# A change to a kernel

A Trainium2 kernel in raw Bass. Each change is traced through the code before it is run; then its result is given, and at the end why.

## The kernel

This version passes the check below. Parts that the changes do not touch are left out, as marked.

~~~python
from collections import defaultdict
from contextlib import ExitStack
from itertools import chain
import numpy as np
import concourse.bass as bass
from concourse import mybir
F32 = mybir.dt.float32
BF16 = mybir.dt.bfloat16
FP16 = mybir.dt.float16
I32 = mybir.dt.int32
U32 = mybir.dt.uint32
ALU = mybir.AluOpType
ACT = mybir.ActivationFunctionType
AX = mybir.AxisListType
P = 128
B, S, D = 2, 128, 256
SKV = 2048
KD = D // P
KT = B * SKV // P
# ... lines 20 to 24 left out
E = 8
FF = 1024
# ... lines 27 to 31 left out
MX_TILES = 3 * D * FF // P // P
# ... lines 33 to 37 left out
UNITS = B * H0
# ... lines 39 to 45 left out
BLK = 512
NB = KT * P // BLK
CHUNK = 1024
NC = KT * P // CHUNK
# ... lines 50 to 52 left out
N_UP = 2.0 ** 24
DG, DW = 4, 32
PAIRS = H1 // DIL
OWN = S // DIL
SEMAPHORES = """
    x_in wqk_in0 wqk_in1 wvo_in0 wvo_in1 c_in0 c_in1 c_in2 c_in3 late_in0 late_in1 wkv_in bkv_in
    mx_in mix_in gate_in expert_in0 expert_in1 expert_in2 bias_in wq1_in bq1_in wp1_in bp1_in mask_in rows_in out_written
    constants ln_dve ln_pool ln_dve0 ln_dve1 ln_pool0 ln_pool1
    xnT_mm xnT_out q_mm q_copied qk_mm qk_hi qk_lo c_hi c_lo_dve c_lo_pool cT_mm cT_dve cT_act wkv_hi wkv_lo
    late_hi late_lo late_turned
    scores raw_max max exp e_hi e_lo hi_turned0 hi_turned1 lo_turned0 lo_turned1 pv inv_sum u_out uT uT_out oT oT_out
    head_out added
    kv k_biased v_biased v_abs k_steps k_rounded k_pool k_cut k_turned0 k_turned1 mx_steps mx_done mx_turned
# ... lines 66 to 72 stand in the diff
def steps(text):
    return {name: n + 1 for n, name in enumerate(text.split())}
CONSTANTS = steps("zeros ones minus_half ident ident16 ident_fp16")
V_SCALE_PE = steps("turned spread inverse")
# ... lines 77 to 83 stand in the diff
QU_PE = steps("xT q qT")
QU_ACT = steps("xT qT0 qT1 qT2 qT3")
# ... lines 86 to 92 stand in the diff
FF_PE = steps("aT g0 u0 g1 u1 g2 u2 g3 u3 mT0 mT1 out")
FF_ACT = steps("aT tanh0 tanh1 tanh2 tanh3 mT0 mT1")
MX = steps("amax power scale top bottom up expo units plus minus cut low")
LN = steps("cross")
LN_STEPS = 7
NORM = steps("mix mix_twice experts attend dilated feed")
NORM_STEPS = 4
MIX_AT = dict(norm=(18, 2), again=(18, 3), scaled=(19, 0), plus=(19, 1), xT=(19, 2), qkv0=(20, 0), qkv1=(20, 2),
# ... lines 101 to 107 stand in the diff
DIL_WOVEN = "apply xT own s0 s1 nat t0+den t1 t2 t3 pv"
FF_WOVEN = "apply units round aT g0 u0 g1 u1 g2 u2 g3 u3 mT0+units1 round1 mT1 down"
QU_AT = dict(norm=(27, 1), apply=(27, 2), xT=(28, 0), q=(28, 2), both=(28, 3), qT=(29, 1))
def spread(ap, dim, n):
    ap = ap.unsqueeze(dim)
    shape = list(ap.shape)
    shape[dim] = n
    return ap.broadcast_to(shape)
# ... lines 116 to 121 left out
    at, slot = {}, start
# ... lines 123 to 128 left out
class Side:
    def __init__(self, *stages):
        self.program = chain(*stages)
        self.slot = next(self.program, None)
    def upto(self, slot):
        while self.slot is not None and self.slot <= slot:
            self.slot = next(self.program, None)
    def rest(self):
        while self.slot is not None:
            self.slot = next(self.program, None)
class Room:
    def __init__(self, *places, shared=False):
        self.places = places
        self.parts = places[0].shape[-1] // D
# ... lines 143 to 145 left out
    def rounds(self, total):
        return [range(lo, min(lo + self.parts, total)) for lo in range(0, total, self.parts)]
class Tiles:
    def __init__(self, nc, stack):
# ... lines 150 to 156 left out
        self.minus_half = sb("minus_half", [P, 4])
        self.x_res = sb("x_res", [P, B, D])
        self.xn = sb("xn", [P, B, D])
        self.xnT = sb("xnT", [P, KD, B * P])
# ... lines 161 to 178 left out
        rest = first[:, MX_TILES * P:].bitcast(F32)
# ... lines 180 to 193 left out
        self.q_scale = sb("q_scale", [P, B, H1])
        self.q_inv = sb("q_inv", [P, B, H1])
        self.norms = sb("norms", [P, 2])
        self.inv_norm = sb("inv_norm", [P, 1])
        place, free = flat(self.cT[:, 0]), 0
        self.mix = {}
# ... lines 200 to 205 left out
    def bank(self, n, m=1):
        return self.psum[:, n * 512:(n + m) * 512]
# ... lines 208 to 252 left out
        self.top = sb("v_tops", [P, KD])
# ... lines 254 to 260 left out
        self.xm = sb("xm", [P, D])
        self.qkv = sb("qkv", [P, 3 * D])
        self.turned = sb("turned", [P, 2, D // 2])
# ... lines 264 to 269 left out
        self.bp1 = sb("bp1", [P, D])
# ... lines 271 to 277 left out
        self.tops = sb("tops", [P, UNITS, NB])
        self.least = sb("least", [P, UNITS])
        self.bias = sb("bias", [P, UNITS])
        self.sums = sb("sums1", [P, UNITS, NC])
        self.total = sb("total", [P, UNITS])
        self.y = flat(m.cT[:, 1]).rearrange("p (a k) -> p a k", a=2)
        self.yT = flat(m.c_nat[:, 1]).rearrange("p (a t q) -> p a t q", a=2, q=P)
# ... lines 285 to 296 left out
        self.top = sb("top", [P, PAIRS])
# ... lines 298 to 313 left out
def dve_layer_norm(dve, m, s, n, src, dst):
    base = LN_STEPS * (n - 1)
    for b in range(B):
        dve.bn_stats(m.stats[:, b, :], src[:, b, :]).then_inc(s["ln_dve"], 1)
    dve.wait_ge(s["ln_dve"], base + 2)
    for b in range(B):
        dve.bn_aggr(m.moments[:, b, :], m.stats[:, b, :]).then_inc(s["ln_dve"], 1)
    dve.wait_ge(s["ln_dve"], base + 4)
    dve.tensor_scalar(m.rstd[:, :], m.moments[:, :, 1], EPS, None, ALU.add).then_inc(s["ln_dve"], 1)
# ... lines 323 to 330 left out
    sem, base = s[f"ln_dve{b}"], NORM_STEPS * (n - 1)
# ... lines 332 to 336 left out
def pool_norm(pool, m, s, b, n):
    pool.wait_ge(s[f"ln_dve{b}"], NORM_STEPS * (n - 1) + 3)
    pool.tensor_tensor(m.rstd[:, b:b + 1], m.rstd[:, b:b + 1], m.minus_half[:, 0:1], ALU.pow).then_inc(
        s[f"ln_pool{b}"], 1)
# ... lines 341 to 344 left out
def pe_leave(pe, room, slot, sem, count):
    if room.shared:
        yield slot + 0.5
        pe.wait_ge(sem, count)
def pe_turn_batch(pe, m, src, ps):
    for k in range(KD):
        ins = pe.transpose(ps[:, k * P:(k + 1) * P], src[:, k * P:(k + 1) * P], m.ident[:, :])
# ... lines 352 to 354 left out
        ins = pe.matmul(ps, m.xnT[:, k, b * P:(b + 1) * P], w[:, k, :], start=k == 0, stop=k == KD - 1)
# ... lines 356 to 381 left out
    h, sem = u % H0, s[f"wqk_in{u % 2}"]
# ... lines 383 to 386 left out
    h, sem = u % H0, s[f"wvo_in{u % 2}"]
# ... lines 388 to 497 left out
    b, at = u // H0, u % 2
# ... lines 499 to 503 left out
        ins = pe.matmul(ps[:, 0:P], c.wq_h[:, at, k, :], m.xnT[:, k, b * P:(b + 1) * P], start=k == 0,
                        stop=k == KD - 1)
# ... lines 506 to 510 left out
        ins = pe.matmul(ps[:, (k + 1) * P:(k + 2) * P], c.wk_h[:, u % 2, k * P:(k + 1) * P], c.qT[:, :],
                        start=True, stop=True)
# ... lines 513 to 554 left out
def act_setup(act, m, c, d, s):
# ... lines 556 to 560 left out
    def turned(g):
# ... lines 562 to 579 left out
def dve_setup(dve, m, c, d, s):
# ... lines 581 to 585 left out
    def turned(g):
# ... lines 587 to 602 left out
def pe_cross(pe, m, c, d, g, s, side):
# ... lines 604 to 633 left out
    def attend(v, q):
# ... lines 635 to 697 left out
def act_cross(act, m, c, s, side):
    s_ps, o_ps, u_ps = m.bank(0, 4), m.bank(6), m.bank(7)[:, 0:D]
    for u in range(UNITS + 3):
# ... lines 701 to 734 left out
        if 0 <= v < UNITS:
# ... lines 736 to 739 left out
            act.mul(c.u_sb[:, :], u_ps, c.inv_sum[:, :]).then_inc(s["u_out"], 1)
        side.upto(4 * u + 3)
def dve_cross(dve, m, c, d, g, s, side):
# ... lines 743 to 749 left out
    for u in range(UNITS + 3):
# ... lines 751 to 753 left out
        if u < UNITS:
# ... lines 755 to 758 left out
            dve.tensor_reduce(limit, s_ps, AX.X, ALU.max, negate=True).then_inc(s["raw_max"], 1)
            dve.wait_ge(s["raw_max"], u + 1)
            dve.tensor_scalar(limit, limit, 1.0 / UP, float(np.log(E_UP)), ALU.mult, ALU.add).then_inc(s["max"], 1)
# ... lines 762 to 774 left out
        if w >= 0:
            dve.wait_ge(s["head_out"], w + 1)
            b = w // H0
            dve.tensor_tensor(m.x_res[:, b, :], m.x_res[:, b, :], o_ps[:, 0:D], ALU.add).then_inc(s["added"], 1)
# ... lines 779 to 792 left out
def dve_key_tile(dve, m, d, s, kt):
# ... lines 794 to 796 left out
    dve.scalar_tensor_tensor(v_tile, ps[:, D:2 * D], 1.0 / UP, d.bkv[:, D:2 * D], ALU.mult, ALU.add).then_inc(
# ... lines 798 to 800 left out
    dve.scalar_tensor_tensor(d.k_tmp[:, :], ps[:, 0:D], 1.0 / UP, d.bkv[:, 0:D], ALU.mult, ALU.add).then_inc(
        s["k_biased"], 1)
    dve.wait_ge(s["k_biased"], kt + 1)
    dve.tensor_reduce(d.k_amax[:, :], heads, AX.X, ALU.max, apply_absolute_value=True).then_inc(s["k_steps"], 1)
# ... lines 805 to 812 left out
    dve.tensor_tensor(heads, heads, spread(d.k_inv[:, :], 2, HD1), ALU.mult).then_inc(s["k_steps"], 1)
    dve.wait_ge(s["k_steps"], 4 * kt + 4)
    dve.tensor_scalar(d.k_int[:, kt % 2, :], d.k_tmp[:, :], ROUND, -ROUND, ALU.add, ALU.add).then_inc(
# ... lines 816 to 826 left out
def dve_slice_units(dve, g, s, n):
    base, sem = (len(MX) - 1) * n, s["mx_steps"]
# ... lines 829 to 834 left out
    dve.tensor_reduce(am, blocks, AX.X, ALU.max, apply_absolute_value=True).then_inc(sem, 1)
# ... lines 836 to 848 left out
    dve.scalar_tensor_tensor(tmp, tmp, ROUND / 2.0, spread(am, 2, MXB), ALU.mult, ALU.max).then_inc(sem, 1)
def dve_slice_round(dve, m, g, s, n):
    base, sem = (len(MX) - 1) * n, s["mx_steps"]
# ... lines 852 to 855 left out
    dve.tensor_tensor(src, src, g.tmp[:, :], ALU.add).then_inc(sem, 1)
    dve.wait_ge(sem, base + MX["plus"])
    dve.tensor_tensor(src, src, g.tmp[:, :], ALU.subtract).then_inc(sem, 1)
    dve.wait_ge(sem, base + MX["minus"])
    dve.tensor_tensor(blocks, blocks, spread(g.lim[:, 0, :], 2, MXB), ALU.min).then_inc(sem, 1)
    dve.wait_ge(sem, base + MX["cut"])
    dve.tensor_tensor(dst, blocks, spread(g.lim[:, 1, :], 2, MXB), ALU.max).then_inc(s["mx_done"], 1)
def dve_value_scales(dve, m, g, s, ps):
    top, sem = g.top[:, :], s["v_scale_dve"]
    dve.wait_ge(s["v_scale_pe"], V_SCALE_PE["turned"])
    dve.tensor_reduce(top, ps[:, 0:D].rearrange("p (k s) -> p k s", k=KD), AX.X, ALU.max).then_inc(sem, 1)
    dve.wait_ge(sem, V_SCALE_DVE["top"])
    dve.tensor_scalar(top, top, 1.0 / 127.0, 1e-8, ALU.mult, ALU.max).then_inc(sem, 1)
    dve.wait_ge(sem, V_SCALE_DVE["clamp"])
    dve.reciprocal(g.inverse[:, :], top).then_inc(sem, 1)
    dve.wait_ge(sem, V_SCALE_DVE["over"])
    for n, (part, unit) in enumerate(((top, N_UP), (g.inverse[:, :], 1.0 / N_UP))):
# ... lines 873 to 878 left out
    dve.tensor_copy(m.mix["v_inv"], ps[:, 0:D]).then_inc(sem, 1)
def dve_value_round(dve, m, s, n):
# ... lines 881 to 885 left out
    dve.tensor_tensor(m.v_int[:, tiles, :], m.v_raw[:, tiles, :], spread(m.mix["v_inv"], 1, 2), ALU.mult).then_inc(
        s["v_rounded"], 1)
def sp_ahead(sp, a, s, t):
    sp.wait_ge(s["added"], UNITS)
# ... lines 890 to 892 left out
    sp.dma_start(a.bp1[:, :], t["L1_xattn_bp"].partition_broadcast(P)).then_inc(s["bp1_in"], 16)
    sp.dma_start(a.mask[:, :], t["dil_mask"]).then_inc(s["mask_in"], 16)
    sp.dma_start(a.row_mask[:, :], t["dil_rows"]).then_inc(s["rows_in"], 16)
def dve_mix(dve, m, x, s, b, room, at):
    sem, w = s[f"mix_dve{b}"], m.mix
    x_b, n_b, m_b = m.x_res[:, b, :], m.xn[:, b, :], x.xm[:, :]
    yield at["norm"]
    dve.wait_ge(s["added"], (b + 1) * H0)
    dve_norm(dve, m, s, b, NORM["mix"], x_b)
    yield at["again"]
    dve_normed(dve, m, s, b, NORM["mix"], x_b, n_b)
    dve.wait_ge(s[f"ln_dve{b}"], NORM_STEPS * NORM["mix"])
# ... lines 905 to 956 stand in the diff
    pe.wait_ge(s["v_scale_dve"], V_SCALE_DVE["inverse"])
    if b > 0:
# ... lines 959 to 965 stand in the diff
        yield at[f"qkv{n}"]
# ... lines 967 to 980 stand in the diff
    yield from pe_leave(pe, room, at["yT"], s[f"mix_act{b}"], MIX_ACT["yT"])
    yield at["out"]
    pe.wait_ge(s[f"mix_act{b}"], MIX_ACT["yT"])
    pe_times(pe, m, b, w["W_out"], room[2][:, 0:D]).then_inc(sem, 1)
    yield from pe_leave(pe, room, at["out"], s[f"mix_dve{b}"], MIX_DVE["added"])
def act_latents(act, m, b, ps):
    return act.copy(m.xnT[:, :, b * P:(b + 1) * P], ps[:, 0:D].rearrange("p (k s) -> p k s", k=KD))
def act_mix(act, m, x, s, b, room, at):
    sem = s[f"mix_act{b}"]
    yield at["xT"]
    act.wait_ge(s[f"mix_pe{b}"], MIX_PE["xT"])
    if b == 0:
# ... lines 993 to 999 stand in the diff
        act.activation(flat(x.turned), x.qkv[:, (n + 1) * D:(n + 2) * D], ACT.Square,
# ... lines 1001 to 1007 stand in the diff
    yield at["norm"]
    dve.wait_ge(s[f"mix_dve{b}"], MIX_DVE["added"])
    dve_norm(dve, m, s, b, NORM["experts"], x_b)
    yield at["apply"]
    dve_normed(dve, m, s, b, NORM["experts"], x_b, m.xn[:, b, :])
    yield at["gate"]
    dve.wait_ge(pe_sem, EX_PE["gate"])
    dve.tensor_copy(m.logits[:, :], room[1][:, 0:E]).then_inc(sem, 1)
# ... lines 1016 to 1024 left out
    dve.tensor_scalar(m.first[:, :], m.second[:, :], 1.0, None, ALU.add).then_inc(sem, 1)
# ... lines 1026 to 1035 left out
    dve.tensor_tensor(m.coef[:, 0, :], m.coef[:, 0, :], m.coef[:, 1, :], ALU.add).then_inc(sem, 1)
    for n, parts in enumerate(room.rounds(E)):
        yield at[f"prod{n}"]
        for e in parts:
# ... lines 1040 to 1042 left out
            dve.scalar_tensor_tensor(x_b, ps, m.coef[:, 0, e:e + 1], x_b, ALU.mult, ALU.add).then_inc(sem, 1)
    yield at["bias"]
    dve.wait_ge(pe_sem, EX_PE["bias"])
    dve.wait_ge(sem, EX_DVE["a7"])
    dve.tensor_tensor(x_b, x_b, room[3 + len(room.rounds(E))][:, 0:D], ALU.add).then_inc(sem, 1)
def pe_experts(pe, m, s, b, room, at, expert_wT=None):
    sem, rounds, count = s[f"ex_pe{b}"], room.rounds(E), len(room.places)
    def wait_place(n):
        last = n - count
        if last == 0:
            pe.wait_ge(s[f"ex_act{b}"], EX_ACT["xT"])
        elif last == 1:
            pe.wait_ge(s[f"ex_dve{b}"], EX_DVE["logits"])
        elif 2 <= last < 2 + len(rounds):
            pe.wait_ge(s[f"ex_dve{b}"], EX_DVE["coef"] + rounds[last - 2].stop)
# ... lines 1058 to 1060 left out
    pe.wait_ge(s[f"ln_dve{b}"], NORM_STEPS * NORM["experts"])
    pe_turn_batch(pe, m, m.xn[:, b, :], room[0]).then_inc(sem, 1)
# ... lines 1063 to 1065 left out
    pe.wait_ge(s[f"ex_act{b}"], EX_ACT["xT"])
    pe_times(pe, m, b, m.gateT, room[1][:, 0:E]).then_inc(sem, 1)
    yield from pe_leave(pe, room, at["gate"], s[f"ex_dve{b}"], EX_DVE["logits"])
    for n, parts in enumerate(rounds):
        yield at[f"prod{n}"]
        wait_place(2 + n)
        if b == 0:
            pe.wait_ge(s[f"expert_in{parts.start // (E // 2)}"], 16)
# ... lines 1074 to 1077 left out
        pe_times(pe, m, b, w[:, :, lo * D:(lo + len(parts)) * D], room[2 + n][:, 0:len(parts) * D]).then_inc(
            sem, len(parts))
        yield from pe_leave(pe, room, at[f"prod{n}"], s[f"ex_dve{b}"], EX_DVE["coef"] + parts.stop)
    yield at["coefT"]
    wait_place(2 + len(rounds))
    pe.wait_ge(s[f"ex_dve{b}"], EX_DVE["coef"])
    pe.transpose(room[2 + len(rounds)][0:E, 0:P], m.coef[:, 0, :], m.ident[:, :]).then_inc(sem, 1)
    yield from pe_leave(pe, room, at["coefT"], s[f"ex_act{b}"], EX_ACT["coefT"])
    yield at["bias"]
    wait_place(3 + len(rounds))
    pe.wait_ge(s["bias_in"], 16)
    pe.wait_ge(s[f"ex_act{b}"], EX_ACT["coefT"])
    pe.matmul(room[3 + len(rounds)][:, 0:D], m.coefT[:, :], m.expert_b[:, :], start=True, stop=True).then_inc(sem, 1)
    yield from pe_leave(pe, room, at["bias"], s[f"ex_dve{b}"], EX_DVE["bias"])
def act_experts(act, m, s, b, room, at):
    sem = s[f"ex_act{b}"]
    yield at["xT"]
    act.wait_ge(s[f"ex_pe{b}"], EX_PE["xT"])
    act_latents(act, m, b, room[0]).then_inc(sem, 1)
# ... lines 1097 to 1101 left out
    act.copy(m.coefT[:, :], room[2 + len(room.rounds(E))][0:E, 0:P]).then_inc(sem, 1)
def dve_queries(dve, m, s, b, room, at):
    sem, n_b = s[f"qu_dve{b}"], m.xn[:, b, :]
    yield at["norm"]
    dve.wait_ge(s[f"ex_dve{b}"], EX_DVE["bias"])
# ... lines 1107 to 1112 left out
    dve.tensor_tensor(n_b, room[1][:, 0:D], m.bq1, ALU.add).then_inc(sem, 1)
    dve.wait_ge(sem, QU_DVE["biased"])
    dve.tensor_scalar(n_b, n_b, HD1 ** -0.5, None, ALU.mult).then_inc(sem, 1)
    heads = n_b.rearrange("p (h d) -> p h d", h=H1)
    qs, qi = m.q_scale[:, b, :], m.q_inv[:, b, :]
    dve.wait_ge(sem, QU_DVE["scaled"])
    dve.tensor_reduce(qs, heads, AX.X, ALU.max, apply_absolute_value=True).then_inc(sem, 1)
# ... lines 1120 to 1125 left out
    dve.tensor_tensor(heads, heads, spread(qi, 2, HD1), ALU.mult).then_inc(sem, 1)
# ... lines 1127 to 1129 left out
    for part in range(2):
        dve.tensor_scalar(m.q_both[:, b, :, part, :], heads, ROUND, -ROUND, ALU.add, ALU.add).then_inc(sem, 1)
def pe_queries(pe, m, s, b, room, at):
    sem = s[f"qu_pe{b}"]
    yield at["xT"]
    pe.wait_ge(s[f"ln_dve{b}"], NORM_STEPS * NORM["attend"])
    pe_turn_batch(pe, m, m.xn[:, b, :], room[0]).then_inc(sem, 1)
    yield from pe_leave(pe, room, at["xT"], s[f"qu_act{b}"], QU_ACT["xT"])
    yield at["q"]
    pe.wait_ge(s[f"qu_act{b}"], QU_ACT["xT"])
# ... lines 1140 to 1146 left out
        ins = pe.transpose(room[2].bitcast(FP16)[:, g * P:(g + 1) * P], q_all[:, g * P:(g + 1) * P],
                           m.ident_fp16[:, :])
    ins.then_inc(sem, 1)
    yield from pe_leave(pe, room, at["qT"], s[f"qu_act{b}"], QU_ACT["qT3"])
def act_queries(act, m, s, b, room, at):
    sem = s[f"qu_act{b}"]
    yield at["xT"]
    act.wait_ge(s[f"qu_pe{b}"], QU_PE["xT"])
    act_latents(act, m, b, room[0]).then_inc(sem, 1)
    yield at["qT"]
    act.wait_ge(s[f"qu_pe{b}"], QU_PE["qT"])
    act.wait_ge(s["q_zeros"], b + 1)
    for r in range(KG):
# ... lines 1160 to 1172 stand in the diff
def pe_attention(pe, m, x, s, side):
    def scores(u, ps, at):
        b, group, r = u // H1, u % H1 // KG, u % KG
        return pe.matmul(ps, m.qT[:, b, group, r, :], m.kT[:, group, at:at + BLK], start=True, stop=True)
    def first(n):
        if n % (NB * H1) == 0:
            pe.wait_ge(s[f"qu_act{n // (NB * H1)}"], QU_ACT["qT3"])
        if n > 2:
            pe.wait_ge(s["q_max"], n - 2)
        scores(n // NB, m.bank(n % 3), n % NB * BLK).then_inc(s["q_first"], 1)
    def second(u, q):
        if NC * u + q > 1:
            pe.wait_ge(s["q_exp"], NC * u + q - 1)
        for n in range(CHUNK // BLK):
            ins = scores(u, m.bank(3 + 2 * (q % 2) + n), q * CHUNK + n * BLK)
        ins.then_inc(s["q_second"], 1)
    def attend(z, half):
        b, h = z // H1, z % H1
        pe.wait_ge(s[f"q_turned{z % 2}{half}"], 16 * (z // 2 + 1))
        if z == H1 and half == 0:
            pe.wait_ge(s["at_dve0"], AT_DVE["over_sum"])
# ... lines 1194 to 1197 left out
        ins.then_inc(s["q_pv"], 1)
    pe.wait_ge(s["v_rounded"], KT // 2)
    ahead = NB + NB // 2
# ... lines 1201 to 1215 left out
def act_attention(act, m, x, s, side):
    for u in range(UNITS):
        b, h = u // H1, u % H1
        act.wait_ge(s["q_bias"], u + 1)
        for q in range(NC):
            act.wait_ge(s["q_second"], NC * u + q + 1)
            if u > 1 and q % 2 == 0:
                act.wait_ge(s[f"q_turned{u % 2}{q // 2}"], 16 * (u // 2))
            act.activation(x.y[:, u % 2, q * CHUNK:(q + 1) * CHUNK], m.bank(3 + 2 * (q % 2), 2), ACT.Exp,
                           bias=x.bias[:, u:u + 1], scale=m.q_scale[:, b, h:h + 1],
                           accum_out=x.sums[:, u, q:q + 1]).then_inc(s["q_exp"], 1)
            side.upto(NC * u + q)
def sp_attention(sp, x, s):
    for u in range(UNITS):
        for half in range(NH):
            sp.wait_ge(s["q_exp"], NC * u + 2 * half + 2)
            if u > 1:
                sp.wait_ge(s["q_pv"], NH * (u - 2) + half + 1)
            tiles = slice(half * KT // 2, (half + 1) * KT // 2)
            sp.dma_start_transpose(x.yT[:, u % 2, tiles, :],
                                   x.y[:, u % 2, half * HALF:(half + 1) * HALF]).then_inc(
# ... lines 1237 to 1263 stand in the diff
    dve.reciprocal(total, total).then_inc(sem, 1)
    dve.wait_ge(s["q_pv"], NH * H1 * (b + 1))
    dve.wait_ge(sem, AT_DVE["over_total"])
    dve.tensor_tensor(att.rearrange("p (h d) -> p h d", h=H1), m.bank(7)[:, 0:D].rearrange("p (h d) -> p h d", h=H1),
                      spread(total, 2, HD1), ALU.mult).then_inc(sem, 1)
    dve.wait_ge(sem, AT_DVE["over_sum"])
# ... lines 1270 to 1277 stand in the diff
    pe.wait_ge(s[f"at_dve{b}"], AT_DVE["by_scale"])
    pe_turn_batch(pe, m, x.att[:, b, :], room[0]).then_inc(sem, 1)
    yield from pe_leave(pe, room, at["yT"], s[f"at_act{b}"], AT_ACT["yT"])
    yield at["out"]
    pe.wait_ge(s[f"at_act{b}"], AT_ACT["yT"])
    pe.wait_ge(s["wp1_in"], 16)
    pe_times(pe, m, b, a.wp1, room[1][:, 0:D]).then_inc(sem, 1)
    yield from pe_leave(pe, room, at["out"], s[f"at_dve{b}"], AT_DVE["added"])
def act_output(act, m, s, b, room, at):
    yield at["yT"]
    act.wait_ge(s[f"at_pe{b}"], AT_PE["yT"])
    act_latents(act, m, b, room[0]).then_inc(s[f"at_act{b}"], 1)
def dve_dilated(dve, m, x, a, s, b, room, at):
    sem, x_b = s[f"dil_dve{b}"], m.x_res[:, b, :]
    yield at["norm"]
    dve.wait_ge(s[f"at_dve{b}"], AT_DVE["added"])
# ... lines 1294 to 1296 left out
    dve.wait_ge(s[f"ln_pool{b}"], NORM["dilated"])
# ... lines 1298 to 1300 left out
        ins = dve.tensor_scalar(x.mine.rearrange("p (n r d) -> p n r d", r=DIL, d=HD1)[:, :, r, :],
                                x_b.rearrange("p (n r d) -> p n r d", r=DIL, d=HD1)[:, :, r, :],
                                m.moments[:, b, 0:1], x.parity[:, r:r + 1], ALU.subtract, ALU.mult)
    ins.then_inc(s[f"ln_dve{b}"], 1)
    yield at["own"]
    dve.wait_ge(s[f"dil_act{b}"], DIL_ACT["xT"])
    tokens = x.mineT.rearrange("p k (n r) -> p k n r", r=DIL)
    dve.tensor_tensor(x.own[:, :, :], tokens[:, :, :, 0], tokens[:, :, :, 1], ALU.add).then_inc(sem, 1)
    for n in range(KD):
# ... lines 1310 to 1312 left out
        dve.scalar_tensor_tensor(x.sc[:, n * DG:(n + 1) * DG, :],
                                 room[1 + n][:, 0:DG * OWN].rearrange("p (a s) -> p a s", a=DG), HD1 ** -0.5,
                                 spread(a.mask[:, :], 1, DG), ALU.mult, ALU.add).then_inc(sem, 1)
    dve.wait_ge(sem, DIL_DVE["s1"])
    dve.tensor_reduce(x.top[:, :], x.sc[:, :, :], AX.X, ALU.max).then_inc(sem, 1)
    dve.wait_ge(sem, DIL_DVE["top"])
    dve.tensor_tensor(x.sc[:, :, :], x.sc[:, :, :], spread(x.top[:, :], 2, OWN), ALU.subtract).then_inc(sem, 1)
    yield at["den"]
    dve.wait_ge(s[f"dil_act{b}"], DIL_ACT["exp"])
    dve.tensor_reduce(x.den[:, :], x.sc[:, :, :], AX.X, ALU.add).then_inc(sem, 1)
# ... lines 1323 to 1330 left out
    dve.tensor_tensor(x.mine.rearrange("p (h d) -> p h d", h=H1),
                      room[8][:, 0:D].rearrange("p (h d) -> p h d", h=H1),
                      spread(x.share.rearrange("p n r -> p (n r)"), 2, HD1), ALU.mult).then_inc(sem, 1)
    dve.wait_ge(sem, DIL_DVE["over"])
    dve.tensor_tensor(x_b, x_b, x.mine[:, :], ALU.add).then_inc(sem, 1)
def pe_dilated(pe, m, x, s, b, room, at):
    sem = s[f"dil_pe{b}"]
    yield at["xT"]
    pe.wait_ge(s[f"ln_dve{b}"], NORM_STEPS * NORM["dilated"])
    pe_turn_batch(pe, m, x.mine, room[0]).then_inc(sem, 1)
    yield from pe_leave(pe, room, at["xT"], s[f"dil_act{b}"], DIL_ACT["xT"])
    for n in range(KD):
        yield at[f"s{n}"]
        pe.wait_ge(s[f"dil_pool{b}"], DG)
        pe.matmul(room[1 + n][:, 0:DG * OWN], x.mineT[:, n, :], flat(x.apart[:, n]), start=True, stop=True).then_inc(
# ... lines 1346 to 1350 left out
        ins = pe.transpose(room[3][0:OWN, k * P:(k + 1) * P], x.own[:, k, :], m.ident[:, :])
# ... lines 1352 to 1364 left out
        ins = pe.matmul(room[8][:, cols], x.scT[:, n, :], x.nat[:, cols], start=True, stop=True)
    ins.then_inc(sem, 1)
    yield from pe_leave(pe, room, at["pv"], s[f"dil_dve{b}"], DIL_DVE["over"])
def act_dilated(act, m, x, s, b, room, at):
    sem = s[f"dil_act{b}"]
    yield at["xT"]
    act.wait_ge(s[f"dil_pe{b}"], DIL_PE["xT"])
# ... lines 1372 to 1381 left out
def dve_block_units(dve, sem, at, src, tmp, amax, lim, largest, mantissa):
    c = ROUND * 2.0 ** -mantissa
    blocks, units = (z.rearrange("p (n m) -> p n m", m=MXB) for z in (src, tmp))
    dve.tensor_reduce(amax, blocks, AX.X, ALU.max, apply_absolute_value=True).then_inc(sem, 1)
# ... lines 1386 to 1395 left out
    dve.scalar_tensor_tensor(units, units, c, spread(amax, 2, MXB), ALU.mult, ALU.max).then_inc(sem, 1)
def dve_block_round(dve, sem, at, src, tmp, dst, lim):
    blocks, out = (z.rearrange("p (n m) -> p n m", m=MXB) for z in (src, dst))
    dve.wait_ge(sem, at + MX["units"])
    dve.tensor_tensor(src, src, tmp, ALU.add).then_inc(sem, 1)
    dve.wait_ge(sem, at + MX["plus"])
    dve.tensor_tensor(src, src, tmp, ALU.subtract).then_inc(sem, 1)
    dve.wait_ge(sem, at + MX["minus"])
    dve.tensor_tensor(blocks, blocks, spread(lim[0], 2, MXB), ALU.min).then_inc(sem, 1)
    dve.wait_ge(sem, at + MX["cut"])
    dve.tensor_tensor(out, blocks, spread(lim[1], 2, MXB), ALU.max).then_inc(sem, 1)
def dve_feed(dve, m, x, s, b, room, at):
    x_b, n_b, mid_sem = m.x_res[:, b, :], m.xn[:, b, :], s[f"ff_mid{b}"]
# ... lines 1409 to 1411 left out
    dve.wait_ge(s[f"dil_dve{b}"], DIL_DVE["added"])
# ... lines 1413 to 1415 left out
    dve.wait_ge(s[f"ln_dve{b}"], NORM_STEPS * NORM["feed"])
# ... lines 1417 to 1420 left out
    for n, parts in enumerate(room.rounds(FF // D)):
# ... lines 1422 to 1424 left out
        dve.wait_ge(s[f"ff_act{b}"], FF_ACT["aT"] + parts.stop)
        dve.scalar_tensor_tensor(mid, mid, 1.0, room[1 + 2 * n][:, 0:wide], ALU.add, ALU.mult).then_inc(
            mid_sem, len(parts))
# ... lines 1428 to 1430 left out
        dve.wait_ge(mid_sem, 2 * parts.start + len(parts))
        dve.wait_ge(s[f"ff_pe{b}"], FF_PE["aT"] + 2 * parts.stop)
        dve.scalar_tensor_tensor(mid, mid, 0.5, room[2 + 2 * n][:, 0:wide], ALU.mult, ALU.mult).then_inc(
            mid_sem, len(parts))
# ... lines 1435 to 1442 left out
    dve.tensor_tensor(x_b, x_b, room[3 + 2 * len(room.rounds(FF // D)) + 2][:, 0:D], ALU.add).then_inc(
# ... lines 1444 to 1455 left out
def pe_feed(pe, m, x, s, b, room, at):
    sem, rounds = s[f"ff_pe{b}"], room.rounds(FF // D)
# ... lines 1458 to 1462 left out
        ins = pe.transpose(room[0].bitcast(BF16)[:, k * P:(k + 1) * P], x.a_q[:, k * P:(k + 1) * P], m.ident16[:, :])
    ins.then_inc(sem, 1)
    yield from pe_leave(pe, room, at["aT"], s[f"ff_act{b}"], FF_ACT["aT"])
    for n, parts in enumerate(rounds):
        for i, name in enumerate("gu"):
# ... lines 1468 to 1473 left out
            ins.then_inc(sem, len(parts))
# ... lines 1475 to 1487 left out
        ins = pe.matmul(room[last + 2][:, 0:D], x.midT[:, f, :], x.w_outT[:, f, :, :], start=f == 0, stop=f == NF - 1)
    ins.then_inc(sem, 1)
    yield from pe_leave(pe, room, at["down"], s[f"written{b}"], 1)
def act_feed(act, m, x, s, b, room, at):
    sem, rounds = s[f"ff_act{b}"], room.rounds(FF // D)
    yield at["aT"]
    act.wait_ge(s[f"ff_pe{b}"], FF_PE["aT"])
    act.copy(flat(x.aT), room[0].bitcast(BF16)[:, 0:D]).then_inc(sem, 1)
    for n, parts in enumerate(rounds):
        yield at[f"g{n}"]
        act.wait_ge(s[f"ff_pe{b}"], FF_PE["aT"] + 2 * parts.start + len(parts))
        act.activation(x.mid[:, parts.start * D:parts.stop * D], room[1 + 2 * n][:, 0:len(parts) * D], ACT.Tanh,
                       scale=0.5).then_inc(sem, len(parts))
    for h in range(2):
        yield at[f"mT{h}"]
# ... lines 1503 to 1512 stand in the diff
    for j in range(DG):
# ... lines 1514 to 1519 stand in the diff
    with ExitStack() as stack:
        s = {n: stack.enter_context(nc.semaphore(n)) for n in SEMAPHORES.split()}
        m = Tiles(nc, stack)
        with ExitStack() as local:
            c = CrossTiles(nc, local, m)
            with ExitStack() as half:
                d = ContextTiles(nc, half)
            with ExitStack() as half:
                g = SliceTiles(nc, half)
                x = MixTiles(nc, half, 0)
            room = Room(m.bank(5))
            mix, experts, queries = slots(MIX_AT), slots(EX_AT), slots(QU_AT)
            sp_load(sp, m, c, d, s, t)
            pool_constants(pool, m, c, s)
            pe_setup(pe, m, c, s)
            act_setup(act, m, c, d, s)
            dve_setup(dve, m, c, d, s)
            pe_cross(pe, m, c, d, g, s, Side(pe_mix(pe, m, x, s, 0, room, mix), pe_experts(pe, m, s, 0, room, experts),
                                             pe_queries(pe, m, s, 0, room, queries)))
            act_cross(act, m, c, s, Side(act_mix(act, m, x, s, 0, room, mix), act_experts(act, m, s, 0, room, experts),
                                         act_queries(act, m, s, 0, room, queries)))
            dve_cross(dve, m, c, d, g, s, Side(dve_mix(dve, m, x, s, 0, room, mix),
# ... lines 1542 to 1548 stand in the diff
        with ExitStack() as local:
            x, y, z, w = MixTiles(nc, local, 1), AttentionTiles(nc, local, m), DilatedTiles(nc, local), \
                FeedTiles(nc, local, m)
            room = Room(m.bank(7)[:, D:2 * D], shared=True)
            mix = dict(norm=-5, again=-4, scaled=-3) | woven(MIX_WOVEN, 1)
            experts = dict(norm=mix["out"]) | woven(EX_WOVEN, mix["out"] + 1)
            queries = dict(norm=experts["bias"]) | woven(QU_WOVEN, experts["bias"] + 1)
# ... lines 1556 to 1564 stand in the diff
                pe_dilated(pe, m, z, s, 0, room, dilated), pe_feed(pe, m, w, s, 0, room, feed)))
            act_attention(act, m, y, s, Side(
                act_mix(act, m, x, s, 1, room, mix), act_experts(act, m, s, 1, room, experts),
                act_queries(act, m, s, 1, room, queries), act_output(act, m, s, 0, room, output),
                act_dilated(act, m, z, s, 0, room, dilated), act_feed(act, m, w, s, 0, room, feed)))
            dve_attention(dve, m, y, s, Side(
                dve_mix(dve, m, x, s, 1, room, mix), dve_experts(dve, m, s, 1, room, experts),
                dve_queries(dve, m, s, 1, room, queries), dve_output(dve, m, y, a, s, 0, room, output),
                dve_dilated(dve, m, z, a, s, 0, room, dilated), dve_feed(dve, m, w, s, 0, room, feed)))
            sp_attention(sp, y, s)
            room, anywhere = Room(*(m.bank(n) for n in range(8))), defaultdict(int)
            Side(pe_output(pe, m, y, a, s, 1, room, anywhere), pe_dilated(pe, m, z, s, 1, room, anywhere),
                 pe_feed(pe, m, w, s, 1, room, anywhere)).rest()
            Side(act_output(act, m, s, 1, room, anywhere), act_dilated(act, m, z, s, 1, room, anywhere),
# ... lines 1579 to 1584 stand in the diff
        sp.wait_ge(s["out_written"], 16 * B)
def constants():
    half = D // 2
    inv_freq = 1.0 / 10000.0 ** (np.arange(0, half, 2, dtype=np.float32) / half)
    angle = np.repeat(np.arange(S, dtype=np.float32)[:, None] * inv_freq[None, :].astype(np.float32), 2, axis=1)
    sign = np.where(np.arange(half) % 2, 1.0, -1.0)
    tok = np.arange(S)
    mask = np.where(tok[:, None] // SEG == tok[None, ::DIL] // SEG, 0.0, NEG)
    rows = np.stack([tok % DIL == r for r in range(DIL)], axis=1)
    return {"rot_cos": np.cos(angle).astype(np.float32), "rot_sin": (np.sin(angle) * sign).astype(np.float32),
# ... lines 1595 to 1619 left out
~~~

## The check

Each version is built for the chip and then run in the instruction-level simulator with its race detector on. The run must end, and the outputs must be finite and agree with the reference within bounds. A version can fail by a data race, a semaphore race, a deadlock, NaN or inf, wrong values, a read of memory that it has not written, or a refusal by the build. The simulator fills memory that was never written with NaN and refuses most reads of bytes that still belong to an earlier tile. The race detector takes semaphore waits and drains, with what follows from them, as order. Queue order serves between TensorE's matmuls and transposes, except in the row-tile case below; on another engine it does not order a compute instruction's write after an earlier compute instruction's read, whatever the distance. It also counts as data races, when nothing orders them, two engines on one PSUM bank and 32-partition quadrant, reads included; two matmuls from different row tiles of one tiling mode into one bank and quadrant; and two Pool instructions in which different Q7 cores both read or both write the same 16 partitions, the cores being counted from each operand's start partition. A wait on an engine's compute instruction covers its earlier compute instructions. Most reads of SBUF or PSUM bytes last written under another tensor's name are refused, padding included.

## Change 1, to the kernel above

~~~diff
--- before.py
+++ after.py
@@ -66,7 +66,7 @@
     v_scale_pe v_scale_dve v_rounded iota q_zeros
     mix_pe0 mix_act0 mix_dve0 mix_pool0 ex_pe0 ex_act0 ex_dve0 qu_pe0 qu_act0 qu_dve0
     mix_pe1 mix_act1 mix_dve1 mix_pool1 ex_pe1 ex_act1 ex_dve1 qu_pe1 qu_act1 qu_dve1
-    at_pe0 at_act0 at_dve0 at_pe1 at_act1 at_dve1 q_first q_max q_least q_bias q_second q_exp q_turned00 q_turned01 q_turned10 q_turned11 q_pv
+    at_pe0 at_act0 at_dve0 at_pool0 at_pe1 at_act1 at_dve1 at_pool1 q_first q_max q_steps q_bias q_second q_exp q_turned00 q_turned01 q_turned10 q_turned11 q_pv
     dil_pe0 dil_act0 dil_dve0 dil_pool0 apart ff_pe0 ff_act0 ff_dve0 ff_mid0 ff_half00 ff_half10 written0
     dil_pe1 dil_act1 dil_dve1 dil_pool1 ff_pe1 ff_act1 ff_dve1 ff_mid1 ff_half01 ff_half11 written1
 """
@@ -77,7 +77,8 @@
 V_SCALE_DVE = steps("top clamp over diag0 diag1 idiag0 idiag1 scale inverse")
 MIX_PE = steps("xT q k v a yT out")
 MIX_ACT = steps("xT k_norm v_norm yT")
-MIX_DVE = steps("gamma beta plus_norm plus_bias q k v turn0 turn1 cos rotated product norms unit a y added")
+MIX_DVE = steps("q k v y added")
+MIX_POOL = steps("gamma beta plus_norm plus_bias turn0 turn1 cos rotated product norms root unit")
 EX_PE = steps("xT gate prod0 prod1 prod2 prod3 prod4 prod5 prod6 prod7 coefT bias")
 EX_ACT = steps("xT exp coefT")
 EX_DVE = steps("logits best gap where where_f plus_one first second coef0 coef1 coef a0 a1 a2 a3 a4 a5 a6 a7 bias")
@@ -86,7 +87,7 @@
 QU_DVE = steps("biased scaled amax clamp inverse over up both0 both1")
 AT_PE = steps("yT out")
 AT_ACT = steps("yT")
-AT_DVE = steps("plus_bias total over_total over_sum by_scale added")
+AT_DVE = steps("total over_total over_sum by_scale added")
 DIL_PE = steps("xT s0 s1 nat t0 t1 t2 t3 pv")
 DIL_ACT = steps("xT nat exp t0 t1 t2 t3")
 DIL_DVE = steps("parity own s0 s1 top less den inv share over added")
@@ -101,7 +102,7 @@
               turn=(20, 3), squares=(21, 0), product=(21, 1), unit=(21, 2), a=(22, 0), yT=(22, 2), out=(23, 0))
 EX_AT = dict(norm=(23, 0), apply=(23, 1), xT=(23, 2), gate=(24, 0), gap=(24, 2), coef=(24, 2), prod0=(24, 3),
              prod1=(25, 1), prod2=(26, 1), prod3=(26, 3), coefT=(27, 0), bias=(27, 1))
-MIX_WOVEN = "xT+plus qkv0 qkv1 qkv2 turn squares product unit a yT out"
+MIX_WOVEN = "xT+plus qkv0 qkv1 qkv2 turn turning squares product unit united a yT out"
 EX_WOVEN = "apply xT gate gap coef+prod0 prod1 prod2 prod3 prod4 prod5 prod6 prod7 coefT bias"
 QU_WOVEN = "apply xT q both qT"
 OUT_WOVEN = "gather yT out"
@@ -905,52 +906,60 @@
     dve_norm(dve, m, s, b, NORM["mix_twice"], n_b)
     yield at["scaled"]
     dve_normed(dve, m, s, b, NORM["mix_twice"], n_b, m_b)
-    dve.wait_ge(s["mix_in"], 16 * 8)
-    dve.wait_ge(s[f"ln_dve{b}"], NORM_STEPS * NORM["mix_twice"])
-    dve.tensor_tensor(m_b, m_b, w["gamma"], ALU.mult).then_inc(sem, 1)
-    dve.wait_ge(sem, MIX_DVE["gamma"])
-    dve.tensor_tensor(m_b, m_b, w["beta"], ALU.add).then_inc(sem, 1)
-    yield at["plus"]
-    dve.tensor_tensor(x_b, x_b, n_b, ALU.add).then_inc(sem, 1)
-    dve.wait_ge(sem, MIX_DVE["plus_norm"])
-    dve.tensor_tensor(x_b, x_b, w["b_out"], ALU.add).then_inc(sem, 1)
     for n, parts in enumerate(room.rounds(3)):
         yield at[f"qkv{n}"]
         cols = slice(parts.start * D, parts.stop * D)
         dve.wait_ge(s[f"mix_pe{b}"], MIX_PE["xT"] + parts.stop)
         dve.tensor_tensor(x.qkv[:, cols], room[1 + n][:, 0:len(parts) * D], w["b_in"][:, cols], ALU.add).then_inc(
             sem, len(parts))
+    yield at["a"]
+    dve.wait_ge(s[f"mix_pe{b}"], MIX_PE["a"])
+    dve.wait_ge(sem, MIX_DVE["q"])
+    dve.scalar_tensor_tensor(m_b, room[0][:, 0:D], 1.0, x.qkv[:, 0:D], ALU.add, ALU.mult).then_inc(sem, 1)
+    yield at["out"]
+    dve.wait_ge(s[f"mix_pe{b}"], MIX_PE["out"])
+    dve.wait_ge(s[f"mix_pool{b}"], MIX_POOL["plus_bias"])
+    dve.tensor_tensor(x_b, x_b, room[2][:, 0:D], ALU.add).then_inc(sem, 1)
+def pool_mix(pool, m, x, s, b, at):
+    sem, w = s[f"mix_pool{b}"], m.mix
+    x_b, n_b, m_b = m.x_res[:, b, :], m.xn[:, b, :], x.xm[:, :]
+    yield at["norm"]
+    pool_norm(pool, m, s, b, NORM["mix"])
+    yield at["again"]
+    pool_norm(pool, m, s, b, NORM["mix_twice"])
+    yield at["scaled"]
+    pool.wait_ge(s["mix_in"], 16 * 8)
+    pool.wait_ge(s[f"ln_dve{b}"], NORM_STEPS * NORM["mix_twice"])
+    pool.tensor_tensor(m_b, m_b, w["gamma"], ALU.mult).then_inc(sem, 1)
+    pool.wait_ge(sem, MIX_POOL["gamma"])
+    pool.tensor_tensor(m_b, m_b, w["beta"], ALU.add).then_inc(sem, 1)
+    yield at["plus"]
+    pool.tensor_tensor(x_b, x_b, n_b, ALU.add).then_inc(sem, 1)
+    pool.wait_ge(sem, MIX_POOL["plus_norm"])
+    pool.tensor_tensor(x_b, x_b, w["b_out"], ALU.add).then_inc(sem, 1)
     yield at["turn"]
     kv_in = x.qkv[:, D:3 * D].rearrange("p (a n) -> p a n", a=2)[:, :, 0:D // 2]
     pairs = kv_in.rearrange("p a (n r) -> p a n r", r=2)
     turned = x.turned.rearrange("p a (n r) -> p a n r", r=2)
     sin = w["rot_sin"].rearrange("p (n r) -> p n r", r=2)
-    dve.wait_ge(sem, MIX_DVE["v"])
+    pool.wait_ge(s[f"mix_dve{b}"], MIX_DVE["v"])
     for r in range(2):
-        dve.tensor_tensor(turned[:, :, :, r], pairs[:, :, :, 1 - r], spread(sin[:, :, r], 1, 2), ALU.mult).then_inc(
+        pool.tensor_tensor(turned[:, :, :, r], pairs[:, :, :, 1 - r], spread(sin[:, :, r], 1, 2), ALU.mult).then_inc(
             sem, 1)
-    dve.wait_ge(sem, MIX_DVE["turn1"])
-    dve.tensor_tensor(kv_in, kv_in, spread(w["rot_cos"], 1, 2), ALU.mult).then_inc(sem, 1)
-    dve.wait_ge(sem, MIX_DVE["cos"])
-    dve.tensor_tensor(kv_in, kv_in, x.turned[:, :, :], ALU.add).then_inc(sem, 1)
+    pool.wait_ge(sem, MIX_POOL["turn1"])
+    pool.tensor_tensor(kv_in, kv_in, spread(w["rot_cos"], 1, 2), ALU.mult).then_inc(sem, 1)
+    pool.wait_ge(sem, MIX_POOL["cos"])
+    pool.tensor_tensor(kv_in, kv_in, x.turned[:, :, :], ALU.add).then_inc(sem, 1)
     yield at["product"]
     key, value = x.qkv[:, D:2 * D], x.qkv[:, 2 * D:3 * D]
-    dve.wait_ge(s[f"mix_act{b}"], MIX_ACT["v_norm"])
-    dve.wait_ge(sem, MIX_DVE["rotated"])
-    dve.tensor_tensor(key, key, value, ALU.mult).then_inc(sem, 1)
-    dve.tensor_tensor(m.inv_norm[:, :], m.norms[:, 0:1], m.norms[:, 1:2], ALU.mult).then_inc(sem, 1)
+    pool.wait_ge(s[f"mix_act{b}"], MIX_ACT["v_norm"])
+    pool.tensor_tensor(key, key, value, ALU.mult).then_inc(sem, 1)
+    pool.tensor_tensor(m.inv_norm[:, :], m.norms[:, 0:1], m.norms[:, 1:2], ALU.mult).then_inc(sem, 1)
+    pool.wait_ge(sem, MIX_POOL["norms"])
+    pool.tensor_tensor(m.inv_norm[:, :], m.inv_norm[:, :], m.minus_half[:, 0:1], ALU.pow).then_inc(sem, 1)
     yield at["unit"]
-    dve.wait_ge(s[f"mix_pool{b}"], 1)
-    dve.tensor_scalar(key, key, m.inv_norm[:, :], None, ALU.mult).then_inc(sem, 1)
-    yield at["a"]
-    dve.wait_ge(s[f"mix_pe{b}"], MIX_PE["a"])
-    dve.tensor_scalar(m_b, room[0][:, 0:D], 0.5, 0.5, ALU.mult, ALU.add).then_inc(sem, 1)
-    dve.wait_ge(sem, MIX_DVE["a"])
-    dve.tensor_tensor(m_b, m_b, x.qkv[:, 0:D], ALU.mult).then_inc(sem, 1)
-    yield at["out"]
-    dve.wait_ge(s[f"mix_pe{b}"], MIX_PE["out"])
-    dve.wait_ge(sem, MIX_DVE["plus_bias"])
-    dve.tensor_tensor(x_b, x_b, room[2][:, 0:D], ALU.add).then_inc(sem, 1)
+    pool.wait_ge(sem, MIX_POOL["root"])
+    pool.tensor_scalar(key, key, m.inv_norm[:, :], None, ALU.mult).then_inc(sem, 1)
 def pe_mix(pe, m, x, s, b, room, at):
     sem, w = s[f"mix_pe{b}"], m.mix
     yield at["xT"]
@@ -959,7 +968,7 @@
         pe.wait_ge(s["added"], UNITS)
         pe.wait_ge(s[f"qu_act{b - 1}"], QU_ACT["qT3"])
     pe.wait_ge(s["mix_in"], 16 * 8)
-    pe.wait_ge(s[f"mix_dve{b}"], MIX_DVE["beta"])
+    pe.wait_ge(s[f"mix_pool{b}"], MIX_POOL["beta"])
     pe_turn_batch(pe, m, x.xm, room[0]).then_inc(sem, 1)
     yield from pe_leave(pe, room, at["xT"], s[f"mix_act{b}"], MIX_ACT["xT"])
     for n, parts in enumerate(room.rounds(3)):
@@ -967,14 +976,14 @@
         if n == 0:
             pe.wait_ge(s[f"mix_act{b}"], MIX_ACT["xT"])
         if n >= len(room.places):
-            pe.wait_ge(s[f"mix_dve{b}"], MIX_DVE["plus_bias"] + room.rounds(3)[n - len(room.places)].stop)
+            pe.wait_ge(s[f"mix_dve{b}"], room.rounds(3)[n - len(room.places)].stop)
         cols = slice(parts.start * D, parts.stop * D)
         pe_times(pe, m, b, w["W_in"][:, :, cols], room[1 + n][:, 0:len(parts) * D]).then_inc(sem, len(parts))
-        yield from pe_leave(pe, room, at[f"qkv{n}"], s[f"mix_dve{b}"], MIX_DVE["plus_bias"] + parts.stop)
+        yield from pe_leave(pe, room, at[f"qkv{n}"], s[f"mix_dve{b}"], parts.stop)
     yield at["a"]
-    pe.wait_ge(s[f"mix_dve{b}"], MIX_DVE["unit"])
+    pe.wait_ge(s[f"mix_pool{b}"], MIX_POOL["unit"])
     pe.matmul(room[0][:, 0:D], m.ones[:, :], x.qkv[:, D:2 * D], start=True, stop=True).then_inc(sem, 1)
-    yield from pe_leave(pe, room, at["a"], s[f"mix_dve{b}"], MIX_DVE["a"])
+    yield from pe_leave(pe, room, at["a"], s[f"mix_dve{b}"], MIX_DVE["y"])
     yield at["yT"]
     pe.wait_ge(s[f"mix_dve{b}"], MIX_DVE["y"])
     pe_turn_batch(pe, m, x.xm, room[1]).then_inc(sem, 1)
@@ -993,7 +1002,7 @@
         act.wait_ge(s["q_mm"], H0)
     act_latents(act, m, b, room[0]).then_inc(sem, 1)
     yield at["squares"]
-    act.wait_ge(s[f"mix_dve{b}"], MIX_DVE["rotated"])
+    act.wait_ge(s[f"mix_pool{b}"], MIX_POOL["rotated"])
     for n in range(2):
         if n > 0:
             act.wait_ge(sem, MIX_ACT["k_norm"])
@@ -1001,7 +1010,7 @@
                        accum_out=m.norms[:, n:n + 1]).then_inc(sem, 1)
     yield at["yT"]
     act.wait_ge(s[f"mix_pe{b}"], MIX_PE["yT"])
-    act_latents(act, m, b, room[1]).then_inc(sem, 1)
+    act.mul(m.xnT[:, :, b * P:(b + 1) * P], room[1][:, 0:D].rearrange("p (k s) -> p k s", k=KD), 0.5).then_inc(sem, 1)
 def dve_experts(dve, m, s, b, room, at):
     sem, pe_sem = s[f"ex_dve{b}"], s[f"ex_pe{b}"]
     x_b = m.x_res[:, b, :]
@@ -1160,13 +1169,11 @@
         rows = slice(r * DW, (r + 1) * DW)
         act.copy(m.qT[rows, b, :, r, :], room[2].bitcast(FP16)[rows, 0:H1 // KG * P].rearrange(
             "p (g c) -> p g c", c=P)).then_inc(sem, 1)
-def pool_latents(pool, m, s, b):
-    pool_norm(pool, m, s, b, NORM["mix"])
-    pool_norm(pool, m, s, b, NORM["mix_twice"])
-    pool.wait_ge(s[f"mix_dve{b}"], MIX_DVE["norms"])
-    pool.tensor_tensor(m.inv_norm[:, :], m.inv_norm[:, :], m.minus_half[:, 0:1], ALU.pow).then_inc(
-        s[f"mix_pool{b}"], 1)
+def pool_experts(pool, m, s, b, at):
+    yield at["norm"]
     pool_norm(pool, m, s, b, NORM["experts"])
+def pool_queries(pool, m, s, b, at):
+    yield at["norm"]
     pool.wait_ge(s["v_rounded"], KT // 2)
     pool.memset(m.qT[:, b], 0.0).then_inc(s["q_zeros"], 1)
     pool_norm(pool, m, s, b, NORM["attend"])
@@ -1237,27 +1244,37 @@
                                        s[f"q_turned{u % 2}{half}"], 16)
 def dve_attention(dve, m, x, s, side):
     ahead = (NB + NB // 2) // 2
+    for n in range(NB * UNITS):
+        if n % 2 == 1:
+            side.upto(n // 2 - ahead)
+        dve.wait_ge(s["q_first"], n + 1)
+        dve.tensor_reduce(x.tops[:, n // NB, n % NB:n % NB + 1], m.bank(n % 3), AX.X, ALU.max, negate=True).then_inc(
+            s["q_max"], 1)
+def pool_attention(pool, m, x, s, side):
+    ahead = (NB + NB // 2) // 2
     for u in range(UNITS):
         b, h = u // H1, u % H1
-        for blk in range(NB):
-            n = NB * u + blk
-            if n % 2 == 1:
-                side.upto(n // 2 - ahead)
-            dve.wait_ge(s["q_first"], n + 1)
-            dve.tensor_reduce(x.tops[:, u, blk:blk + 1], m.bank(n % 3), AX.X, ALU.max, negate=True).then_inc(
-                s["q_max"], 1)
-        dve.wait_ge(s["q_max"], NB * (u + 1))
-        dve.tensor_reduce(x.least[:, u:u + 1], x.tops[:, u, :], AX.X, ALU.min).then_inc(s["q_least"], 1)
-        dve.wait_ge(s["q_least"], u + 1)
-        dve.tensor_scalar(x.bias[:, u:u + 1], x.least[:, u:u + 1], m.q_scale[:, b, h:h + 1],
-                          float(np.log(255.0 / N_UP)), ALU.mult, ALU.add).then_inc(s["q_bias"], 1)
+        least = x.least[:, u:u + 1]
+        for k in range(NB // 2):
+            top = [x.tops[:, u, n:n + 1] for n in range(2 * k + (k > 0), min(2 * k + 3, NB))]
+            side.upto(NC * u + k - ahead)
+            pool.wait_ge(s["q_max"], min(NB * u + 2 * k + 3, NB * (u + 1)))
+            if k > 0:
+                pool.wait_ge(s["q_steps"], NC * u + k)
+            if k == 0:
+                ins = pool.tensor_scalar(least, top[0], top[1], top[2], ALU.min, ALU.min)
+            elif k < NB // 2 - 1:
+                ins = pool.tensor_scalar(least, least, top[0], top[1], ALU.min, ALU.min)
+            else:
+                ins = pool.tensor_scalar(least, least, top[0], m.q_scale[:, b, h:h + 1], ALU.min, ALU.mult)
+            ins.then_inc(s["q_steps"], 1)
+        pool.wait_ge(s["q_steps"], NC * (u + 1))
+        pool.tensor_scalar(x.bias[:, u:u + 1], least, float(np.log(255.0 / N_UP)), None, ALU.add).then_inc(s["q_bias"], 1)
 def dve_output(dve, m, x, a, s, b, room, at):
     sem, x_b, att = s[f"at_dve{b}"], m.x_res[:, b, :], x.att[:, b, :]
     units = slice(b * H1, (b + 1) * H1)
     total = x.total[:, units]
     yield at["gather"]
-    dve.wait_ge(s["bp1_in"], 16)
-    dve.tensor_tensor(x_b, x_b, a.bp1[:, :], ALU.add).then_inc(sem, 1)
     dve.wait_ge(s["q_exp"], NC * H1 * (b + 1))
     dve.tensor_reduce(total, x.sums[:, units, :], AX.X, ALU.add).then_inc(sem, 1)
     dve.wait_ge(sem, AT_DVE["total"])
@@ -1270,8 +1287,13 @@
     dve.tensor_tensor(att, att, m.v_scale[:, :], ALU.mult).then_inc(sem, 1)
     yield at["out"]
     dve.wait_ge(s[f"at_pe{b}"], AT_PE["out"])
-    dve.wait_ge(sem, AT_DVE["plus_bias"])
+    dve.wait_ge(s[f"at_pool{b}"], 1)
     dve.tensor_tensor(x_b, x_b, room[1][:, 0:D], ALU.add).then_inc(sem, 1)
+def pool_output(pool, m, a, s, b, at):
+    yield at["gather"]
+    pool.wait_ge(s["bp1_in"], 16)
+    pool.wait_ge(s[f"ln_dve{b}"], NORM_STEPS * NORM["attend"])
+    pool.tensor_tensor(m.x_res[:, b, :], m.x_res[:, b, :], a.bp1[:, :], ALU.add).then_inc(s[f"at_pool{b}"], 1)
 def pe_output(pe, m, x, a, s, b, room, at):
     sem = s[f"at_pe{b}"]
     yield at["yT"]
@@ -1503,10 +1525,15 @@
         act.wait_ge(s[f"ff_pe{b}"], FF_PE[f"mT{h}"])
         act.copy(flat(x.midT[:, h * NF // 2:(h + 1) * NF // 2, :]),
                  room[3 + 2 * len(rounds) + h].bitcast(BF16)[:, 0:NF // 2 * P]).then_inc(sem, 1)
-def pool_last(pool, m, x, s, b):
+def pool_dilated(pool, m, x, s, b, at):
+    yield at["norm"]
     pool_norm(pool, m, s, b, NORM["dilated"])
     if b == 0:
         pool.memset(x.apart[:, :, :, :], 0.0).then_inc(s["apart"], 1)
+    yield at["xT"]
+    steps_done = at["xT"] + (NB + NB // 2) // 2 if b == 0 else NC * UNITS
+    pool.wait_ge(s["q_steps"], steps_done)
+    pool.wait_ge(s["q_bias"], steps_done // NC)
     pool.wait_ge(s["apart"], 1)
     pool.wait_ge(s[f"dil_act{b}"], DIL_ACT["xT"])
     tokens = x.mineT.rearrange("p k (n r) -> p k n r", r=DIL)
@@ -1514,6 +1541,9 @@
         rows = slice(j * DW, (j + 1) * DW)
         pool.tensor_tensor(x.apart[rows, :, j, :], tokens[rows, :, :, 0], tokens[rows, :, :, 1], ALU.add).then_inc(
             s[f"dil_pool{b}"], 1)
+    pool.wait_ge(s[f"dil_pool{b}"], DG)
+def pool_feed(pool, m, s, b, at):
+    yield at["norm"]
     pool_norm(pool, m, s, b, NORM["feed"])
 def perceiver(nc, t):
     pe, act, dve, pool, sp = nc.tensor, nc.scalar, nc.vector, nc.gpsimd, nc.sync
@@ -1542,7 +1572,8 @@
                                                dve_experts(dve, m, s, 0, room, experts),
                                                dve_queries(dve, m, s, 0, room, queries)))
             pool_cross(pool, m, c, d, s)
-            pool_latents(pool, m, s, 0)
+            Side(pool_mix(pool, m, x, s, 0, mix), pool_experts(pool, m, s, 0, experts),
+                 pool_queries(pool, m, s, 0, queries)).rest()
             sp_cross(sp, m, c, d, g, s, t)
         a = AheadTiles(nc, stack, m)
         sp_ahead(sp, a, s, t)
@@ -1556,9 +1587,10 @@
             output = woven(OUT_WOVEN, NC * (H1 + 1) + 1)
             dilated = dict(norm=output["out"]) | woven(DIL_WOVEN, output["out"] + 1)
             feed = dict(norm=dilated["pv"]) | woven(FF_WOVEN, dilated["pv"] + 1)
-            pool_latents(pool, m, s, 1)
-            for b in range(B):
-                pool_last(pool, m, z, s, b)
+            pool_attention(pool, m, y, s, Side(
+                pool_mix(pool, m, x, s, 1, mix), pool_experts(pool, m, s, 1, experts),
+                pool_queries(pool, m, s, 1, queries), pool_output(pool, m, a, s, 0, output),
+                pool_dilated(pool, m, z, s, 0, dilated), pool_feed(pool, m, s, 0, feed)))
             pe_attention(pe, m, y, s, Side(
                 pe_mix(pe, m, x, s, 1, room, mix), pe_experts(pe, m, s, 1, room, experts, a.expert_wT),
                 pe_queries(pe, m, s, 1, room, queries), pe_output(pe, m, y, a, s, 0, room, output),
@@ -1579,6 +1611,8 @@
                  act_feed(act, m, w, s, 1, room, anywhere)).rest()
             Side(dve_output(dve, m, y, a, s, 1, room, anywhere), dve_dilated(dve, m, z, a, s, 1, room, anywhere),
                  dve_feed(dve, m, w, s, 1, room, anywhere)).rest()
+            Side(pool_output(pool, m, a, s, 1, anywhere), pool_dilated(pool, m, z, s, 1, anywhere),
+                 pool_feed(pool, m, s, 1, anywhere)).rest()
         for b in range(B):
             sp.wait_ge(s[f"written{b}"], 1)
             sp.dma_start(t["out"][b], m.x_res[:, b, :]).then_inc(s["out_written"], 16)
~~~

### Trace

1. Diff hunks in order.
- Semaphores: adds `at_pool0`, `at_pool1`; `q_least` becomes `q_steps`.
- Tables: `MIX_DVE` shrinks to 5, `MIX_POOL` has 12, `AT_DVE` loses `plus_bias`. `MIX_WOVEN` gains `turning` and `united`.
- `dve_mix` is split with the new `pool_mix`, touching `x.xm`, `x.qkv`, `x.turned`, `m.inv_norm`, `m.x_res`.
- `pe_mix` and `act_mix` get new waits; yT is scaled by 0.5.
- `pool_latents` becomes `pool_experts` and `pool_queries`.
- `dve_attention` keeps the block maxima; `pool_attention` folds `x.tops` into `x.least` and `x.bias`.
- `dve_output` loses the bp1 add to `pool_output`.
- `pool_last` becomes `pool_dilated` and `pool_feed`, with core waits.
- The driver uses Sides on Pool.

2. Sizes. `KT`=32, so `NB`=8, `NC`=4, `NB//2`=4 and `ahead`=6. `x.sc` takes KD*DG = 8 rows for `PAIRS`. With two residues per pair, as `tokens[..., 0]` and `[..., 1]` show, H1=16. The attention index `b = u // H1` gives UNITS=32. Semaphores grow by two.

3. Pool mix counts: gamma 1, beta 2, plus_norm 3, plus_bias 4, turn0 5, turn1 6, cos 7, rotated 8, product 9, norms 10, root 11, unit 12. The increments come in that order, one each. DVE gives q, k, v = 1, 2, 3, then y 4, added 5. PE now waits `room.rounds(3)[...].stop` with no offset, which matches q at 1.

4. Is `b_in` read on DVE before its load, now that `mix_in` has left DVE? DVE waits `mix_pe >= MIX_PE["xT"] + parts.stop`, and PE waited `mix_in` 128 before xT. The order carries through. Pool waits `mix_in` itself before gamma, which serves `b_out` and the rotary tables.

5. Data in `pool_mix`. `m_b` comes from DVE's `mix_twice` normalisation; Pool waits `ln_dve >= 8`. PE transposes after beta=2. DVE rewrites `m_b` only after `MIX_PE["a"]`, which is past that transpose. The turn steps wait v=3; cos waits turn1, so both reads of `kv_in` have ended. ACT's squares write `x.turned` after rotated=8. The product step overwrites `key` after `v_norm`, which follows both squares and rotated. The pow waits 10, and unit waits 11, covering product. PE waits 12.

6. `x_b`: plus_norm reads `n_b`, written before the `ln_dve` 8 wait. DVE's earlier reads of `x_b` lie before it too. The final DVE add waits plus_bias=4, and later writes to `n_b` come after it. Does the removed wait on `rotated` before the product leave a read-after-write? ACT's `v_norm` follows ACT's wait for it, so no.

7. Arithmetic: before, (0.5a+0.5)*q; now (a+1)*q, with `act.mul(..., 0.5)` on the transpose. The values agree. The new `scalar_tensor_tensor` has one PSUM input, `room[0]`, and one from SBUF, so the Trainium skill's one-PSUM-input limit in "PSUM — Partial Sum Buffer" holds. `pe_leave` for a now waits y, the sole reader of that bank. No moved Pool instruction has a PSUM operand.

8. `pool_attention`, u=0: k=0 takes tops 0,1,2 at `q_max` 3; k=1 takes 3,4 at 5; k=2 takes 5,6 at 7; k=3 takes 7 at 8 and multiplies by `q_scale`. All eight are used. u=16: waits 131, 133, 135, 136. u=31: 251, 253, 255, 256. The chain waits are `q_steps >= 4u+k`, and the bias waits 4(u+1). The final form is min(tops)*q_scale + log, as before. The b=1 `q_scale` was written on DVE around slot 40, long before `q_max` 136 (slot 61).

9. Can Pool's side stall? Pool reaches slot s before step s+6, having needed at most `q_max` 2(s+5)+3 = 2s+13. DVE reaches slot s at n=2s+13, with exactly 2s+13 increments made. At s=-5 both stand at 3; at s=71 both at 155. Neither is kept behind the other. ACT at slot s needs the bias for unit s//4; for s=73 that is unit 18, completed at step 75, before Pool's slot 73 at step 79.

10. The two added names push mix out to 17, experts bias to 35, and queries qT to 42. Does that delay block `first(128)`? PE runs about six slots ahead, so unit 16's first block falls near slot 58. There is room. `output` starts at 4*17+1=69; the 29 slots used after it end at 107, below Pool's and DVE's last slot 121. The body of `woven` is left out; integer slots are taken from its printed use.

11. ACT squares (slot 9) need Pool rotated (slot 6), whose step 11 wait is `q_max` 24. PE's `a` (slot 14) needs unit (slot 11), whose last step wait is 35, below the 12+2*15 first blocks already issued. No ring of waits appears.

12. Quarter-row Pool work. `apart[rows]` at rows 32 to 63 uses other Q7 cores than full-height steps do under the check's counting. "GPSIMD Engine Reference" in the Trainium skill says consecutive Pool instructions are no barrier between cores. For b=0, dilated xT is slot 74: `steps_done`=80, which is exactly the number of `q_steps` increments before it, and `q_bias` 20 matches u=20. When the number is a multiple of 4, the `q_bias` wait covers the last bias instruction. After the four adds, `dil_pool >= DG` guards the next steps. Between the four adds the partitions are disjoint.

13. b=1: `steps_done`=128, `q_bias` 32. The later full-height `pool_output` and `pool_norm` are not covered by those. They are covered by `dil_act1` xT: ACT waits PE, PE waits `ln_dve1`, and DVE waited `ln_pool1` for dilated. The `apart` rewrite also follows PE's b=0 products through this chain.

14. `pool_output`: waits `bp1_in` and `ln_dve` 16, after the attend reads of `x_res`. DVE's final add waits `at_pool` 1. The remaining `AT_DVE` names keep their increment order: total 1, over_total 2, over_sum 3, by_scale 4, added 5.

15. First writes by Pool into reused space: `x.turned` follows `mix_dve` v and thus PE and DVE history; `x.least` follows `q_max`. Layouts of the earlier tiles and `pool_cross` are left out, so any overlap there is not followed further. In phase one, Pool's sequence norm, mix, experts, queries follows the dependency order, so `.rest()` does not invert it.

16. Weighing: no printed line gives a certain fault. The riskiest access is the quarter-row `apart` add among full-height Pool steps, closed by `pool.wait_ge(s["q_steps"], steps_done)` with `q_bias` before it and `pool.wait_ge(s[f"dil_pool{b}"], DG)` after. The forecast is a pass, with some risk in unseen slot and tile lines.

Verdict before the run: it passes the check (chance of passing: 82 in 100).

### Result

The version passed the check. It also gave the right result on a Trainium2 chip.

## Why change 1 passed

A near version failed with a data race:

~~~text
RaceCondition: Serialization hazard (Pool instruction with Q7 core 2 reading SBUF partitions 32-47 then Pool instruction with Q7 core 0 reading SBUF partitions 32-47): the earlier instruction is Pool instruction #251 and engine Pool is only synchronized with Pool instructions through #250 when the current instruction issues; two Q7 cores both reading, or both writing, the same 16 SBUF partitions at the same time can corrupt data and hang the Pool engine (seen on trn2 hardware). Make the Pool engine wait for the earlier instruction's completion before it issues the current one.
Earlier instruction:
[cut]
~~~

From that version to this one (the hunks that bear on the fault; 2 others are left out):

~~~diff
--- before.py
+++ after.py
@@ -1532,4 +1532,7 @@
         pool.memset(x.apart[:, :, :, :], 0.0).then_inc(s["apart"], 1)
     yield at["xT"]
+    steps_done = at["xT"] + (NB + NB // 2) // 2 if b == 0 else NC * UNITS
+    pool.wait_ge(s["q_steps"], steps_done)
+    pool.wait_ge(s["q_bias"], steps_done // NC)
     pool.wait_ge(s["apart"], 1)
     pool.wait_ge(s[f"dil_act{b}"], DIL_ACT["xT"])
@@ -1539,4 +1542,5 @@
         pool.tensor_tensor(x.apart[rows, :, j, :], tokens[rows, :, :, 0], tokens[rows, :, :, 1], ALU.add).then_inc(
             s[f"dil_pool{b}"], 1)
+    pool.wait_ge(s[f"dil_pool{b}"], DG)
 def pool_feed(pool, m, s, b, at):
     yield at["norm"]
~~~

The easiest place to break is `pool_dilated`, now woven between the full-height steps of `pool_attention`. In the near version the quarter-row adds into `x.apart[rows, :, j, :]` had no wait on the newest of those steps. By the check's core count, a full-height step reads partitions 32-47 on core 2, while the `j = 1` add, starting at partition 32, reads them on core 0. That is the pair of cores in the message. Instruction #251 is likely the bias `tensor_scalar` of `u = 19`. xT is slot 74, reached by `side.upto` at `u = 20, k = 0`. That call stands after the `q_steps` wait for the last step, but no wait on Pool covers the bias instruction issued since, so the newest full-height instruction is unwaited, as "only synchronized with Pool instructions through #250" says.

`pool.wait_ge(s["q_steps"], steps_done)` now asks for 80, exactly the increments issued by then. `q_bias` asks for 20, which covers the bias instruction, the newest here. Afterwards `pool.wait_ge(s[f"dil_pool{b}"], DG)` holds the following full-height step behind the four adds; the message does not show that reverse pair. For b=1 the waits are 128 and 32. The deciding rule comes from the message.

The trace in hindsight. The forecast was right. Step 12 decided it: it recounted 80 and 20 and named both guards; step 13 closed b=1. The slot numbers in steps 8 to 12 rest on the left-out body of `woven`, and the lead of PE in steps 10 and 11 on left-out lines of `pe_attention`. Step 15 left the tile layouts and `pool_cross` unfollowed. The pass settles those doubts for the checker, and the correct chip run shows a right result there without proving the absence of every hazard. The trace named no fault.

To carry over. When partial-partition Pool instructions are woven among full-height ones, count start-relative Q7 cores and check for a completion wait on both sides: one covering the newest full-height instruction before them, one covering the partial ones after.
